# A change to a kernel

A Trainium2 kernel in raw Bass. Each change is traced through the code before it is run; then its result is given, and at the end why.

## The inputs

From the reference program:

~~~python
kernel_name = 'mk_flamingo_gated_d1_seqx_r4_39e51c'
~~~

The reference program's inputs, by name, type and shape:

~~~text
x: float32 [8, 256, 512]
ctx_2048: float32 [8, 256, 512]
g_xattn: float32 [1]
g_ffn: float32 [1]
L0_xattn_ssm_kernel: float32 [32, 512]
L0_xattn_D: float32 [32]
L0_ffn_gate_w: float32 [16, 512]
L0_ffn_w1: float32 [16, 352, 512]
L0_ffn_w2: float32 [16, 512, 352]
L0_ffn_w3: float32 [16, 352, 512]
L0_ffn_sw1: float32 [704, 512]
L0_ffn_sw2: float32 [512, 704]
L0_ffn_sw3: float32 [704, 512]
~~~

## The kernel

This version passes the check below. Parts that the changes do not touch are left out, as marked.

~~~python
# ... lines 1 to 4 stand in the diff
F32R = mybir.dt.float32r
BF16 = mybir.dt.bfloat16
I32 = mybir.dt.int32
U32 = mybir.dt.uint32
ALU = mybir.AluOpType
ACT = mybir.ActivationFunctionType
AX = mybir.AxisListType
P = 128
BATCH, HEADS, HD, L = 8, 32, 8, 512
ROWS = BATCH * HEADS * HD
TILES = ROWS // P
BLOCKS = L // P
# ... lines 17 to 22 left out
EXPERTS, INTER = 16, 352
SHARED = 2
W13 = BLOCKS * 2 * INTER
ICH = (INTER + P - 1) // P
IPAD = ICH * P
# ... lines 28 to 35 stand in the diff
STAGE = SHARED * WROW // TILES
EPS = 1e-5
# ... lines 38 to 43 stand in the diff
    def __add__(self, k):
        return At(self.b + k, self.a, self.i, self.n)
    def __sub__(self, k):
        return self + (-k)
    def __mul__(self, k):
        return At(self.b * k, self.a * k, self.i, self.n)
    def half(self):
        assert self.a % 2 == 0
        return At(self.b // 2, self.a // 2, self.i, self.n)
    @property
    def odd(self):
        assert self.a % 2 == 0
        return self.b % 2
    def within(self, low, high):
        ends = {low <= self.b < high, low <= self.b + self.a * (self.n - 1) < high}
        assert len(ends) == 1
        return ends.pop()
    @property
    def v(self):
        return self.b if self.i is None else self.i * self.a + self.b
def wait(eng, sem, count):
    count = count if isinstance(count, At) else At(count)
    if count.i is None and count.b <= 0:
        return
    assert count.b > 0
    eng.wait_ge(sem, count.v)
def view(ap, offset, dims):
    return bass.AP(ap.tensor, ap.offset + offset, [list(ap.ap[0])] + dims)
def program(nc, x, ctx_ext, conv_rows, conv_d, gates, gate_w, weights, out):
    ctx = ExitStack()
    with ctx:
        def sem(name):
            return ctx.enter_context(nc.semaphore(name))
        def sem2(name):
            return [sem(name + "0"), sem(name + "1")]
        def sb(name, shape, dt=F32, stack=ctx):
            return stack.enter_context(nc.sbuf_tensor(name, shape, dt))
# ... lines 81 to 92 stand in the diff
        bank = [ctx.enter_context(nc.psum_tensor(f"bank{n}", [P, 512], F32)) for n in range(8)]
        ps_conv = [[bank[0], bank[1]], [bank[2], bank[3]]]
        ps_o, ps_q, ps_t, ps_gate = bank[4], bank[5], bank[6], bank[7]
        ps_h, ps_ht, ps_y = [[bank[0], bank[1]], [bank[4], bank[5]]], bank[2], [bank[3], bank[7]]
        ps_rank, ps_total, ps_table = bank[4], bank[5], bank[7]
# ... lines 98 to 112 stand in the diff
        stage = sb2("stage", [P, STAGE], F32, one)
        toep_hi, toep_lo = sb2("toep_hi", [P, 2 * L], F32R, one), sb2("toep_lo", [P, 2 * L], F32R, one)
        tT = sb2("tT", [P, L], F32, one)
        t1 = sb2("t1", [P, L], F32, one)
        x2 = sb2("x2", [P, L], F32, one)
# ... lines 118 to 125 left out
        xn = sb2("xn", [P, L], F32, one)
        q = sb2("q", [P, BLOCKS * GROUPS * EXT], F32, one)
        prod = sb2("prod", [P, PRODROWS * P], F32, one)
        krow = sb("krow", [HEADS, 640], F32, one)
# ... lines 130 to 136 stand in the diff
        hT_hi = sb2("hT_hi", [P, IPAD], F32R)
        hT_lo = sb2("hT_lo", [P, IPAD], F32R)
        ys = sb2("ys", [P, L])
        w_hi = [sb("w_hi0", [P, WROW], F32R)]
        w_lo = [sb("w_lo0", [P, WROW], F32R)]
        route = ExitStack()
        io = sb("io", [P, P], F32, route)
        iob = sb("iob", [P, P], BF16, route)
        upper = sb("upper", [P, P], BF16, route)
        ones = sb("ones", [P, P], BF16, route)
# ... lines 147 to 166 left out
        field = sb("field", [P, 2 * TILES, FIELDS, SLOTS], BF16, route)
# ... lines 168 to 176 left out
        raw = sb("raw", [P, 2 * WROW])
        gates_in = sem("gates_in")
        consts_in, kpad_in, kpad_ok, kpad_out = sem("consts_in"), sem("kpad_in"), sem("kpad_ok"), sem("kpad_out")
        setup_dve, setup_pool, gate_tanh = sem("setup_dve"), sem("setup_pool"), sem("gate_tanh")
# ... lines 181 to 185 left out
        conv_ok, prod_ok, summed = sem("conv_ok"), sem("prod_ok"), sem("summed")
        x2_ok, stat2, std2, rstd2, t_ok = sem("x2_ok"), sem("stat2"), sem("std2"), sem("rstd2"), sem("t_ok")
        t_turned, tT_ok, gate_ok, logits_ok = sem("t_turned"), sem("tT_ok"), sem("gate_ok"), sem("logits_ok")
        shi_ok, slo_ok = sem("shi_ok"), sem("slo_ok")
        x2_out, t_out, tT_out = sem2("x2_out"), sem2("t_out"), sem2("tT_out")
# ... lines 191 to 206 stand in the diff
            for t in range(3):
                turn(At(t))
            n = (TILES - 4) // 2
            with eng.Fori(0, n) as i:
# ... lines 211 to 244 stand in the diff
            wait(eng, kvl2_ok, t)
            wait(eng, ctx_in[p], (t.half() + 1) * 16)
            g, hb = BLOCKS * 2, HD * BATCH
            eng.tensor_tensor(view(kv[:], 0, [[PAIRS * BATCH, g], [hb, 4], [1, hb]]),
# ... lines 249 to 251 left out
            eng.tensor_tensor(view(kv[:], 4 * hb, [[PAIRS * BATCH, g], [1, hb // 2]]),
                              view(cx[p][:], 0, [[EXT * BATCH, g], [1, hb // 2]]),
                              view(cx[p][:], hb // 2, [[EXT * BATCH, g], [1, hb // 2]]),
                              ALU.mult).then_inc(kv_ok, 1)
        def split_toep(eng, t):
# ... lines 257 to 274 stand in the diff
        def field_of(n_):
            return view(field[:], n_ * SLOTS, [[FIELDS * SLOTS, NK], [1, SLOTS]])
        @block.sync
        def _(sp):
# ... lines 279 to 307 left out
            for t in (At(0), At(1)):
                load(t, "xr")
# ... lines 310 to 316 stand in the diff
            def turn(t):
                first, ahead = t.within(0, 1), not t.within(TILES - 2, TILES)
# ... lines 319 to 337 left out
            with sp.Fori(0, n) as i:
                turn(At(1, 2, i, n))
# ... lines 340 to 370 stand in the diff
                for n_ in pieces:
# ... lines 372 to 408 stand in the diff
                act.activation(sd1[t.odd][:, 0:1], mv1[t.odd][:, 1:2], ACT.Sqrt, bias=small[:, 0:1]).then_inc(std1, 1)
            def std_x2(t):
                wait(act, stat2, (t + 1) * 2)
                act.activation(sd2[t.odd][:, 0:1], mv2[t.odd][:, 1:2], ACT.Sqrt, bias=small[:, 0:1]).then_inc(std2, 1)
            def norm_x(t):
# ... lines 414 to 416 left out
                act.activation(xn[p][:], xt[p][:], ACT.Identity, bias=mv1[p][:, 2:3],
                               scale=sd1[p][:, 1:2]).then_inc(xn_ok, 1)
# ... lines 419 to 457 left out
            def turn(t):
# ... lines 459 to 466 left out
                if not t.within(TILES - 1, TILES):
                    std_x(t + 1)
                    norm_x(t + 1)
                    q_copy(t + 1)
# ... lines 471 to 544 stand in the diff
            def stats(src, st, mv, ok, t):
                p = t.odd
                dve.bn_stats(st[p][:], src[p][:]).then_inc(ok, 1)
# ... lines 548 to 611 left out
            dve.memset(prod[0][:], 0.0).then_inc(setup_dve, 1)
            scale_x(At(0))
            dve.memset(prod[1][:], 0.0).then_inc(setup_dve, 1)
# ... lines 615 to 621 stand in the diff
                if not first:
                    residual(t - 1)
                if not first and not t.within(1, 2):
# ... lines 625 to 631 left out
                if not last:
                    scale_x(t + 1)
# ... lines 634 to 645 stand in the diff
            dve.wait_ge(slo_ok, TILES)
            dve.wait_ge(conv_ok, 8 * TILES)
# ... lines 648 to 690 stand in the diff
                ins.then_inc(rt, 1)
# ... lines 692 to 842 left out
            def tables():
# ... lines 844 to 854 left out
                did(dve.tensor_tensor(tab[:, 2, :], tab[:, 2, :], tab[:, 0, :], ALU.add))
                did(dve.tensor_tensor(sf[:, :, 2], tab[:, 3, :], tab[:, 4, :], ALU.add))
                chain()
# ... lines 858 to 864 stand in the diff
                    dve.wait_ge(r_const, 1)
                    dve.memset(texp[:, 0:1], -1.0).then_inc(rt, 1)
                    count[0] += 1
                    did(dve.tensor_scalar(tcmp[:, 0, 0:T_], io[:, 0:T_], float(P), None, ALU.mult))
                    pick_experts(range(T_))
                if u == 2:
                    masks()
                if u == 4:
                    rows_of_experts()
                if u == 5:
                    tiles_of_experts()
                if u == 6:
                    slots()
                if u == 7:
                    softmax_weights()
                if u == 8:
                    tiles_of_choices()
                    places(0)
                if u == 9:
                    places(1)
                    places(2)
                if u == 10:
                    places(3)
                if u == 11:
                    expert_of_tiles()
                if u == 12:
                    halves_of_tiles()
                if u == 13:
                    experts_behind()
                if u == 14:
# ... lines 895 to 901 stand in the diff
            def turn_rows(src, dst, ok):
                for c in range(BLOCKS):
                    last = pe.transpose(dst[:, c * P:(c + 1) * P], src[:, c * P:(c + 1) * P], ident[:])
                last.then_inc(ok, 1)
# ... lines 906 to 949 left out
            def turn(t):
# ... lines 951 to 963 left out
                if not last:
                    turn_q(t + 1)
                sum_rows(t, 2)
# ... lines 967 to 1046 stand in the diff
                        mm = pe.matmul(ps_table[:, 0:FIELDS * SLOTS], place[:, k, :],
# ... lines 1048 to 1054 stand in the diff
                      allow_small_or_imprecise_dtypes=True).then_inc(setup_pool, 1)
            pool.wait_ge(setup_pool, 1)
            pool.tensor_scalar(ident[:], slot_info[:, 0:P].bitcast(F32), 0.0, None, ALU.is_equal).then_inc(setup_pool, 1)
# ... lines 1058 to 1084 left out
            pool.iota(io[:], [[1, P]], base=0, channel_multiplier=0,
                      allow_small_or_imprecise_dtypes=True).then_inc(setup_pool, 1)
            pool.iota(place[:, 0, :], [[1, P]], base=0, channel_multiplier=-1,
                      allow_small_or_imprecise_dtypes=True).then_inc(setup_pool, 1)
            pool.iota(trow[:], [[0, 2], [1, TILES]], base=0, channel_multiplier=0,
                      allow_small_or_imprecise_dtypes=True).then_inc(setup_pool, 1)
# ... lines 1091 to 1157 stand in the diff
    from concourse.bass_utils import run_bass_kernel_spmd as run
    def a(name):
# ... lines 1160 to 1164 left out
    def up(w1, w3):
        w = np.stack([w1, w3], 1).reshape(-1, 2, INTER, BLOCKS, P)
        return w.transpose(0, 4, 3, 1, 2).reshape(-1, P, W13)
    def down(w2):
        w = np.zeros((w2.shape[0], IPAD, L), w2.dtype)
        w[:, :INTER] = w2.transpose(0, 2, 1)
        return w.reshape(-1, ICH, P, L).transpose(0, 2, 1, 3).reshape(-1, P, W2)
    sw1, sw3 = (a("L0_ffn_" + n).reshape(SHARED, INTER, L) for n in ("sw1", "sw3"))
    sw2 = a("L0_ffn_sw2").reshape(L, SHARED, INTER).transpose(1, 0, 2)
    routed = np.concatenate([up(a("L0_ffn_w1"), a("L0_ffn_w3")), down(a("L0_ffn_w2"))], 2)
    shared = np.concatenate([up(sw1, sw3), down(sw2)], 2)
    shared = shared.transpose(1, 0, 2).reshape(P, TILES, STAGE).transpose(1, 0, 2).reshape(SHARED * P, WROW)
# ... lines 1177 to 1188 left out
    aps = [nc.dram_tensor(k, v.shape, mybir.dt.from_np(v.dtype), kind="ExternalInput").ap() for k, v in arrays.items()]
    aps.append(nc.dram_tensor("out_0", (ROWS, L), F32, kind="ExternalOutput").ap())
# ... lines 1191 to 1193 left out
~~~

## The check

Each version is built for the chip and then run in the instruction-level simulator with its race detector on. The run must end, and the outputs must be finite and agree with the reference within bounds. A version can fail by a data race, a semaphore race, a deadlock, NaN or inf, wrong values, a read of memory that it has not written, or a refusal by the build. The simulator fills memory that was never written with NaN and refuses most reads of bytes that still belong to an earlier tile.

## Change 1, to the kernel above

~~~diff
--- before.py
+++ after.py
@@ -1,4 +1,5 @@
 from contextlib import ExitStack
+from dataclasses import dataclass
 import concourse.bass as bass
 from concourse import mybir
 F32 = mybir.dt.float32
@@ -28,8 +29,6 @@
 W2 = ICH * L
 WROW = W13 + W2
 HALF = W13 // 2
-W2_DVE = W13 + (ICH - 1) * L
-UNITS2 = SHARED * TILES
 SLOT_TILES = (2 * ROWS + EXPERTS * (P - 1)) // P
 SLOTS = SLOT_TILES + 1
 KV_DVE = 1280
@@ -38,6 +37,34 @@
 SKIP = 1 << 20
 INFO = 6
 FIELDS = 6
+LEAD = 11
+EVERY = 8
+@dataclass(frozen=True)
+class Unit:
+    n: int
+    routed: bool
+    i: int
+    half: int
+    o: int
+    @property
+    def last(self):
+        return self.routed or self.half == SHARED - 1
+def phase_two():
+    order, rest = [(False, j) for j in range(LEAD)], list(range(LEAD, TILES))
+    for s in range(SLOT_TILES):
+        order.append((True, s))
+        if s % EVERY == EVERY - 1 and rest:
+            order.append((False, rest.pop(0)))
+    assert not rest
+    units = []
+    for o, (routed, i) in enumerate(order):
+        for half in range(1 if routed else SHARED):
+            units.append(Unit(len(units), routed, i, half, o))
+    return order, units
+ORDER, UNITS = phase_two()
+FIRST_R = next(u.n for u in UNITS if u.routed)
+N_UNITS = len(UNITS)
+ROUTED_AT = {u.i: u.n for u in UNITS if u.routed}
 class At:
     def __init__(self, b, a=0, i=None, n=1):
         self.a, self.b, self.i, self.n = (a, b, i, n) if i is not None else (0, b, None, 1)
@@ -81,12 +108,10 @@
         def sb2(name, shape, dt=F32, stack=ctx):
             return [sb(name + "0", shape, dt, stack), sb(name + "1", shape, dt, stack)]
         kpad = nc.dram_tensor("kpad", (HEADS, 640), F32, kind="Internal").ap()
-        x2_rows = nc.dram_tensor("x2_rows", (ROWS, L), F32, kind="Internal").ap()
         t_rows = nc.dram_tensor("t_rows", (ROWS, L), F32, kind="Internal").ap()
         tT_rows = nc.dram_tensor("tT_rows", (ROWS, L), F32, kind="Internal").ap()
         toeplitz = bass.AP(kpad.tensor, 0, [[2 * 640, TILES], [1, P], [640, 2], [1, L]])
         x_t = x.rearrange("(t p) l -> t p l", p=P)
-        x2_t = x2_rows.rearrange("(t p) l -> t p l", p=P)
         t_t = t_rows.rearrange("(t p) l -> t p l", p=P)
         tT_t = tT_rows.rearrange("(t p) l -> t p l", p=P)
         out_t = out.rearrange("(t p) l -> t p l", p=P)
@@ -98,15 +123,14 @@
         ident = sb("ident", [P, P])
         small = sb("small", [P, 8])
         gts = sb("gts", [P, 2])
-        ahop, hop, phop = sb("ahop", [P, 7]), sb("hop", [P, 2]), sb("phop", [P, 5])
+        hop = sb("hop", [P, 2])
         gw = sb("gw", [P, BLOCKS * EXPERTS])
         shared_hi = sb("shared_hi", [P, SHARED * WROW], F32R)
         shared_lo = sb("shared_lo", [P, SHARED * WROW], F32R)
         logits = sb("logits", [P, TILES * EXPERTS])
         slot_info = sb("slot_info", [P, 3 * SLOTS], I32)
         tile_info = sb("tile_info", [P, INFO * SLOTS], I32)
-        gat_i = sb2("gat_i", [P, 3], I32)
-        sca_i = sb2("sca_i", [P, 3], I32)
+        own_row = sb("own_row", [P, TILES], I32)
         one = ExitStack()
         cx = sb2("cx", [P, BLOCKS * GROUPS * EXT], F32, one)
         toep = sb2("toep", [P, 2 * L], F32, one)
@@ -130,7 +154,6 @@
         drow = sb("drow", [HEADS, 1], F32, one)
         one.close()
         tn = sb2("tn", [P, L])
-        x2in = sb2("x2in", [P, L])
         tT_hi = sb2("tT_hi", [P, L], F32R)
         tT_lo = sb2("tT_lo", [P, L], F32R)
         hid = sb2("hid", [P, IPAD])
@@ -191,16 +214,15 @@
         rt, r_const, r_exp, r_count, r_table = sem("rt"), sem("r_const"), sem("r_exp"), sem("r_count"), sem("r_table")
         r_both, r_tiles, r_places, r_weights = sem("r_both"), sem("r_tiles"), sem("r_places"), sem("r_weights")
         r_fields, r_done = sem("r_fields"), sem("r_done")
-        tn_in, x2_in, row_in = sem2("tn_in"), sem2("x2_in"), sem2("row_in")
+        tn_in, row_in = sem2("tn_in"), sem2("row_in")
         tile_turned, tTh_ok, tTl_ok = sem("tile_turned"), sem("tTh_ok"), sem("tTl_ok")
         up_ok, silu_ok, hid_ok = sem("up_ok"), sem("silu_ok"), sem("hid_ok")
         hid_turned, hTh_ok, hTl_ok, down_ok = sem("hid_turned"), sem("hTh_ok"), sem("hTl_ok"), sem("down_ok")
-        y_ok, yr_ok, out_ok = sem("y_ok"), sem("yr_ok"), sem2("out_ok")
+        y_ok = sem("y_ok")
         raw_in = [sem2("rawA_in"), sem2("rawB_in"), sem2("rawC_in")]
-        hi2_ok, lo2_ok = sem("hi2_ok"), sem("lo2_ok")
         hi_ok = [sem("hiA_ok"), sem("hiB_ok"), sem("hiC_ok")]
         lo_ok = [sem("loA_ok"), sem("loB_ok"), sem("loC_ok")]
-        gidx_ok, sidx_ok, added, hid_zero = sem("gidx_ok"), sem("sidx_ok"), sem2("added"), sem("hid_zero")
+        added, hid_zero = sem2("added"), sem("hid_zero")
         PIECE = [(0, HALF), (HALF, W13), (W13, WROW)]
         block = ctx.enter_context(nc.Block())
         def pairs(eng, turn):
@@ -211,34 +233,39 @@
                 for o in (3, 4):
                     turn(At(o, 2, i, n))
             turn(At(TILES - 1))
-        LOOP2 = (16, 3)
-        LOOP3 = (6, 19)
-        LAST = SLOT_TILES + 3
         FREE_H = 8
-        def steps(eng, step, after=lambda u: None):
-            for u in range(-1, LOOP2[0]):
-                step(At(u))
-                after(u)
-            with eng.Fori(0, LOOP2[1]) as i:
-                for o in range(4):
-                    step(At(LOOP2[0] + o, 4, i, LOOP2[1]))
-            for u in range(LOOP2[0] + 4 * LOOP2[1], UNITS2 + LOOP3[0]):
-                step(At(u))
-            with eng.Fori(0, LOOP3[1]) as i:
-                for o in range(2):
-                    step(At(UNITS2 + LOOP3[0] + o, 2, i, LOOP3[1]))
-            for u in range(UNITS2 + LOOP3[0] + 2 * LOOP3[1], UNITS2 + LAST):
-                step(At(u))
-        def shared(u):
-            return u.within(0, UNITS2)
-        def routed(u):
-            return u.within(UNITS2, UNITS2 + SLOT_TILES)
-        def tile_of(u):
-            return u.half() if shared(u) else u - TILES
+        def unit(n):
+            return UNITS[n] if 0 <= n < N_UNITS else None
+        def fills_at(n):
+            u, out = unit(n), []
+            if n == 0:
+                out.append(2)
+            if u and u.last:
+                out.append(u.o + 3)
+            return [o for o in out if o < len(ORDER)]
+        def prepares_at(n):
+            u = unit(n)
+            out = [1] if n == 0 else [u.o + 2] if u and u.last else []
+            return [o for o in out if o < len(ORDER)]
+        def split_up_at(n):
+            u = unit(n)
+            if n == FIRST_R - 1:
+                return 0
+            return u.i + 1 if u and u.routed and u.i + 1 < SLOT_TILES else None
+        def split_down_at(n):
+            u = unit(n - 1)
+            return u.i if u and u.routed else None
+        def done_at(n):
+            u = unit(n - 3)
+            return u.o if u and u.last else None
+        def tn_count(o):
+            return 16 * sum(ORDER[k][0] == ORDER[o][0] for k in range(o % 2, o + 1, 2))
+        def last_unit(o):
+            return max((u.n for u in UNITS if u.o == o), default=-1)
         def half_of(eng, s):
-            return eng.value_load(tile_info[0:1, bass.ds(s.v * INFO + 2, 1)], min_val=0, max_val=WROW)
+            return eng.value_load(tile_info[0:1, s * INFO + 2:s * INFO + 3], min_val=0, max_val=WROW)
         def wait_raw(eng, n, s):
-            wait(eng, raw_in[n][(s - 1).odd], ((s + 1).half()) * 16 if not (s - 1).odd else (s.half() + 1) * 16)
+            eng.wait_ge(raw_in[n][(s - 1) % 2], 16 * ((s + 1) // 2 if s % 2 else s // 2 + 1))
         def form(eng, t):
             p = t.odd
             wait(eng, kvl_ok, t)
@@ -257,18 +284,10 @@
             p = t.odd
             wait(eng, toeph_ok, t + 1)
             eng.tensor_tensor(toep_lo[p][:], toep[p][:], toep_hi[p][:].bitcast(F32), ALU.subtract).then_inc(toepl_ok, 1)
-        def h_bank(u):
-            return ps_h[1 if u.within(FREE_H, UNITS2 + LAST) and u.odd else 0]
-        def y_bank(u):
-            return ps_y[0 if shared(u) else u.odd]
-        def turned_at(u):
-            if shared(u) and not u.odd:
-                return [u.half() + 1]
-            if u.within(UNITS2 - 1, UNITS2):
-                return [At(TILES + 1)]
-            if routed(u) and routed(u + 2):
-                return [tile_of(u + 2)]
-            return []
+        def h_bank(n):
+            return ps_h[1 if n >= FREE_H and n % 2 else 0]
+        def y_bank(o):
+            return ps_y[0 if o < LEAD else o % 2]
         R_PICK = 2 + 2 * TILES
         R_EXP = R_PICK + 7
         NK = 2 * TILES
@@ -310,7 +329,7 @@
                 load(t, "stage")
             def store(t, which):
                 p = t.odd
-                to, src, ready, done = {"x2": (x2_t, x2, x2_ok, x2_out), "t": (t_t, t1, t_ok, t_out),
+                to, src, ready, done = {"x2": (out_t, x2, x2_ok, x2_out), "t": (t_t, t1, t_ok, t_out),
                                         "tT": (tT_t, tT, tT_ok, tT_out)}[which]
                 wait(sp, ready, t + 1)
                 sp.dma_start(to[bass.ds(t.v, 1)].rearrange("x p c -> (x p) c"), src[p][:]).then_inc(done[p], 16)
@@ -340,31 +359,25 @@
                 turn(At(2, 2, i, n))
             for t in range(TILES - 3, TILES - 1):
                 turn(At(t))
-            def load_rows(j):
-                p = j.odd
-                wait(sp, tTl_ok, j - 1)
-                sp.dma_start(tn[p][:], tT_t[bass.ds(j.v, 1)].rearrange("x p c -> (x p) c")).then_inc(tn_in[p], 16)
-                wait(sp, y_ok, j - 1)
-                sp.dma_start(x2in[p][:], x2_t[bass.ds(j.v, 1)].rearrange("x p c -> (x p) c")).then_inc(x2_in[p], 16)
+            def load_rows(o):
+                routed, j = ORDER[o]
+                if not routed:
+                    wait(sp, tTl_ok, o - 1)
+                    sp.dma_start(tn[o % 2][:], tT_t[j]).then_inc(tn_in[o % 2], 16)
             sp.wait_ge(kv_ok, 2 * TILES)
             sp.wait_ge(toepl_ok, TILES)
             for p in (0, 1):
                 sp.wait_ge(tT_out[p], 16)
-                sp.wait_ge(x2_out[p], 16)
-            load_rows(At(0))
-            load_rows(At(1))
+            load_rows(0)
+            load_rows(1)
             turn(At(TILES - 1))
             for which in ("x2", "t", "tT"):
                 store(At(TILES - 1), which)
             for p in (0, 1):
                 for stored in (x2_out, t_out, tT_out):
                     sp.wait_ge(stored[p], 16 * TILES // 2)
-            def store_rows(j):
-                p = j.odd
-                wait(sp, y_ok, j + 1)
-                sp.dma_start(out_t[bass.ds(j.v, 1)].rearrange("x p c -> (x p) c"), ys[p][:]).then_inc(out_ok[p], 16)
             def info(s, field, most):
-                return sp.value_load(tile_info[0:1, bass.ds(s.v * INFO + field, 1)], min_val=0, max_val=most)
+                return sp.value_load(tile_info[0:1, s * INFO + field:s * INFO + field + 1], min_val=0, max_val=most)
             LAST_ROW = (EXPERTS - 1) * P
             def load_next(s, pieces):
                 row, new, half = info(s, 3, LAST_ROW), info(s, 4, 1), info(s, 5, WROW)
@@ -372,37 +385,31 @@
                     a, b = PIECE[n_]
                     wait_raw(sp, n_, s)
                     wait(sp, lo_ok[n_], s)
-                    if n_ == 2:
-                        wait(sp, lo2_ok, s)
                     sp.dma_start(raw[:, bass.ds(half + a, b - a)], weights[bass.ds(row, P), a:b],
-                                 cond=(new > 0)).then_inc(raw_in[n_][s.odd], 16)
-            def step(u):
-                if u.within(0, UNITS2 - 2 * 2) and u.odd:
-                    load_rows((u - 1).half() + 2)
-                if shared(u) and u.odd and shared(u - 3) and u.within(3, UNITS2):
-                    store_rows((u - 3).half())
-                if u.within(UNITS2 - 3, UNITS2 - 2):
+                                 cond=(new > 0)).then_inc(raw_in[n_][s % 2], 16)
+            for n in range(N_UNITS + 3):
+                u = unit(n)
+                for o in fills_at(n):
+                    load_rows(o)
+                if n == 16:
                     sp.wait_ge(r_done, 1)
-                    row = info(At(0), 0, LAST_ROW)
+                    row = info(0, 0, LAST_ROW)
                     for n_ in range(3):
                         a, b = PIECE[n_]
                         sp.dma_start(raw[:, a:b], weights[bass.ds(row, P), a:b]).then_inc(raw_in[n_][1], 16)
-                    load_next(At(0), (0, 1, 2))
-                if routed(u) and routed(u + 2):
-                    load_next(u + 1 - UNITS2, (0, 1))
-                if routed(u) and routed(u - 2):
-                    load_next(u - 1 - UNITS2, (2,))
-                if u.within(UNITS2 + 2, UNITS2 + 3):
-                    store_rows(At(TILES - 1))
-            steps(sp, step)
+                    load_next(0, (0, 1, 2))
+                if u and u.routed and u.i + 1 < SLOT_TILES - 1:
+                    load_next(u.i + 1, (0, 1))
+                if u and u.routed and 2 <= u.i:
+                    load_next(u.i - 1, (2,))
             for p in (0, 1):
-                sp.wait_ge(added[p], 16 * ((SLOT_TILES + 1 - p) // 2))
-                sp.wait_ge(out_ok[p], 16 * TILES // 2)
+                sp.wait_ge(added[p], 16 * ((len(ORDER) + 1 - p) // 2))
+                sp.wait_ge(x2_out[p], 16 * TILES // 2)
         @block.scalar
         def _(act):
             act.wait_ge(gates_in, 16)
             act.activation(small[:, 1:3], gts[:], ACT.Tanh).then_inc(gate_tanh, 1)
-            act.wait_ge(setup_dve, 3)
+            act.wait_ge(setup_dve, 2)
             act.activation(small[:, 3:4], small[:, 0:1], ACT.Sqrt)
             def std_x(t):
                 wait(act, stat1, (t + 1) * 2)
@@ -471,74 +478,67 @@
                 if not t.within(0, 1):
                     tT_copy(t - 1)
             pairs(act, turn)
-            def tile_hi(j):
-                if j.within(0, TILES):
-                    wait(act, tn_in[j.odd], (j.half() + 1) * 16)
-                    wait(act, up_ok, (j - 1) * 2)
-                    act.activation(tT_hi[j.odd][:], tn[j.odd][:], ACT.Copy).then_inc(tTh_ok, 1)
+            def tile_hi(o):
+                routed, i = ORDER[o]
+                if routed:
+                    act.wait_ge(tile_turned, i + 1)
+                    src = ps_t
                 else:
-                    wait(act, tile_turned, j - TILES + 1)
-                    act.activation(tT_hi[j.odd][:], ps_t[:], ACT.Copy).then_inc(tTh_ok, 1)
-            def step(u):
-                s = u - UNITS2
-                if routed(u - 3):
-                    v = u - 3
-                    wait(act, down_ok, v + 1)
-                    wait(act, added[v.odd], (v - UNITS2).half() * 16)
-                    wait(act, sidx_ok, v - UNITS2 + 1)
-                    if v.within(UNITS2, UNITS2 + 2):
-                        wait(act, out_ok[v.odd], 16 * TILES // 2)
-                    act.activation(ys[v.odd][:], y_bank(v)[:], ACT.Copy,
-                                   scale=sca_i[v.odd][:, 2:3].bitcast(F32)).then_inc(yr_ok, 1)
-                if routed(u + 1):
-                    v = u + 1
-                    half = half_of(act, v - UNITS2)
-                    for n_ in (0, 1):
-                        a, b = PIECE[n_]
-                        wait_raw(act, n_, v - UNITS2)
-                        wait(act, up_ok, v - 1)
-                        c = 1 + n_ + 2 * v.odd
-                        act.activation(ahop[:, c:c + 1], ahop[:, 0:1], ACT.Copy)
-                        act.activation(w_hi[v.odd][:, a:b], raw[:, bass.ds(half + a, b - a)],
-                                       ACT.Copy).then_inc(hi_ok[n_], 1)
-                if routed(u - 1):
-                    v = u - 1
-                    half = half_of(act, v - UNITS2)
-                    wait_raw(act, 2, v - UNITS2)
-                    wait(act, down_ok, v - 1)
-                    c = 5 + v.odd
-                    act.activation(ahop[:, c:c + 1], ahop[:, 0:1], ACT.Copy)
-                    act.activation(w_hi[v.odd][:, W13:W2_DVE], raw[:, bass.ds(half + W13, W2_DVE - W13)],
-                                   ACT.Copy).then_inc(hi_ok[2], 1)
-                if shared(u) or routed(u):
-                    wait(act, hid_turned, u - 1)
-                    if shared(u) and u.within(0, 2):
-                        wait(act, hid_zero, 2)
-                    wait(act, up_ok, u + 1)
-                    act.activation(hid[u.odd][:, 0:INTER], h_bank(u)[0][:, 0:INTER], ACT.Silu).then_inc(silu_ok, 1)
-                v = u - 1
-                if shared(v) or routed(v):
-                    wait(act, down_ok, v - 1)
-                    wait(act, hid_turned, v + 1)
-                    act.activation(hT_hi[v.odd][:], ps_ht[:, 0:IPAD], ACT.Copy).then_inc(hTh_ok, 1)
-                for j in turned_at(u):
-                    tile_hi(j)
-            tile_hi(At(0))
+                    act.wait_ge(tn_in[o % 2], tn_count(o))
+                    wait(act, up_ok, last_unit(o - 2) + 1)
+                    src = tn[o % 2]
+                act.activation(tT_hi[o % 2][:], src[:], ACT.Copy).then_inc(tTh_ok, 1)
+            tile_hi(0)
             std_x2(At(TILES - 1))
             act.activation(small[:, 4:5], small[:, 0:1], ACT.Silu)
             norm_x2(At(TILES - 1))
-            def after(u):
-                if u == 0:
+            def weigh_out(o):
+                routed, i = ORDER[o]
+                act.wait_ge(down_ok, last_unit(o) + 1)
+                wait(act, added[o % 2], o // 2 * 16)
+                by = slot_info[:, 3 * i + 2:3 * i + 3].bitcast(F32) if routed else small[:, 2:3]
+                act.activation(ys[o % 2][:], y_bank(o)[:], ACT.Copy, scale=by).then_inc(y_ok, 1)
+            for n in range(N_UNITS + 3):
+                if (o := done_at(n)) is not None:
+                    weigh_out(o)
+                if (s := split_up_at(n)) is not None:
+                    half = half_of(act, s)
+                    for n_ in (0, 1):
+                        a, b = PIECE[n_]
+                        wait_raw(act, n_, s)
+                        if s >= 2:
+                            act.wait_ge(up_ok, ROUTED_AT[s - 2] + 1)
+                        act.activation(w_hi[s % 2][:, a:b], raw[:, bass.ds(half + a, b - a)],
+                                       ACT.Copy).then_inc(hi_ok[n_], 1)
+                if (s := split_down_at(n)) is not None:
+                    half = half_of(act, s)
+                    wait_raw(act, 2, s)
+                    if s >= 2:
+                        act.wait_ge(down_ok, ROUTED_AT[s - 2] + 1)
+                    act.activation(w_hi[s % 2][:, W13:WROW], raw[:, bass.ds(half + W13, W2)],
+                                   ACT.Copy).then_inc(hi_ok[2], 1)
+                if unit(n):
+                    wait(act, hid_turned, n - 1)
+                    if n < 2:
+                        act.wait_ge(hid_zero, 2)
+                    act.wait_ge(up_ok, n + 1)
+                    act.activation(hid[n % 2][:, 0:INTER], h_bank(n)[0][:, 0:INTER], ACT.Silu).then_inc(silu_ok, 1)
+                if unit(n - 1):
+                    m = n - 1
+                    wait(act, down_ok, m - 1)
+                    act.wait_ge(hid_turned, m + 1)
+                    act.activation(hT_hi[m % 2][:], ps_ht[:, 0:IPAD], ACT.Copy).then_inc(hTh_ok, 1)
+                for o in prepares_at(n):
+                    tile_hi(o)
+                if n == 0:
                     tT_copy(At(TILES - 1))
-                if u == 4:
+                if n == 4:
                     act.wait_ge(rt, R_EXP)
                     act.activation(lex[:], lex[:], ACT.Exp).then_inc(r_exp, 1)
-            steps(act, step, after)
         @block.vector
         def _(dve):
             dve.memset(krow[:], 0.0).then_inc(setup_dve, 1)
             dve.memset(small[:, 0:1], EPS).then_inc(setup_dve, 1)
-            dve.memset(ahop[:], 0.0).then_inc(setup_dve, 1)
             dve.memset(hop[:], 0.0).then_inc(setup_dve, 1)
             dve.wait_ge(kpad_in, 32)
             dve.tensor_tensor(krow[:, P - 1:P], krow[:, P - 1:P], drow[:], ALU.add).then_inc(kpad_ok, 1)
@@ -615,7 +615,7 @@
             split_kv(At(0))
             split_toep(dve, At(0))
             dve.wait_ge(gate_tanh, 1)
-            dve.wait_ge(setup_dve, 6)
+            dve.wait_ge(setup_dve, 5)
             def turn(t):
                 first, last = t.within(0, 1), t.within(TILES - 1, TILES)
                 products(t, 0)
@@ -634,12 +634,12 @@
                     split_kv(t + 1)
                 products(t, 3)
             pairs(dve, turn)
-            def tile_lo(j):
-                wait(dve, tTh_ok, j + 1)
-                src = tn[j.odd] if j.within(0, TILES) else ps_t
-                dve.tensor_tensor(tT_lo[j.odd][:], src[:], tT_hi[j.odd][:].bitcast(F32),
+            def tile_lo(o):
+                dve.wait_ge(tTh_ok, o + 1)
+                src = ps_t if ORDER[o][0] else tn[o % 2]
+                dve.tensor_tensor(tT_lo[o % 2][:], src[:], tT_hi[o % 2][:].bitcast(F32),
                                   ALU.subtract).then_inc(tTl_ok, 1)
-            tile_lo(At(0))
+            tile_lo(0)
             logits_copy(At(TILES - 2))
             residual(At(TILES - 1))
             scale_x2(At(TILES - 1))
@@ -648,43 +648,6 @@
             dve.memset(hid[0][:, INTER:IPAD], 0.0).then_inc(hid_zero, 1)
             dve.memset(hid[1][:, INTER:IPAD], 0.0).then_inc(hid_zero, 1)
             dve.wait_ge(hid_zero, 2)
-            def step(u):
-                if routed(u + 1):
-                    v = u + 1
-                    half = half_of(dve, v - UNITS2)
-                    for n_ in (0, 1):
-                        a, b = PIECE[n_]
-                        wait(dve, hi_ok[n_], v - UNITS2 + 1)
-                        dve.tensor_tensor(w_lo[v.odd][:, a:b], raw[:, bass.ds(half + a, b - a)],
-                                          w_hi[v.odd][:, a:b].bitcast(F32), ALU.subtract).then_inc(lo_ok[n_], 1)
-                if routed(u - 1):
-                    v = u - 1
-                    half = half_of(dve, v - UNITS2)
-                    wait_raw(dve, 2, v - UNITS2)
-                    wait(dve, down_ok, v - 1)
-                    dve.tensor_scalar(w_hi[v.odd][:, W2_DVE:WROW], raw[:, bass.ds(half + W2_DVE, WROW - W2_DVE)], 1.0,
-                                      None, ALU.mult).then_inc(hi2_ok, 1)
-                    wait(dve, hi2_ok, v - UNITS2 + 1)
-                    dve.tensor_tensor(w_lo[v.odd][:, W2_DVE:WROW], raw[:, bass.ds(half + W2_DVE, WROW - W2_DVE)],
-                                      w_hi[v.odd][:, W2_DVE:WROW].bitcast(F32), ALU.subtract).then_inc(lo2_ok, 1)
-                if shared(u) or routed(u):
-                    wait(dve, silu_ok, u + 1)
-                    dve.tensor_tensor(hid[u.odd][:, 0:INTER], hid[u.odd][:, 0:INTER], h_bank(u)[1][:, 0:INTER],
-                                      ALU.mult).then_inc(hid_ok, 1)
-                v = u - 1
-                if shared(v) or routed(v):
-                    wait(dve, hTh_ok, v + 1)
-                    dve.tensor_tensor(hT_lo[v.odd][:], ps_ht[:, 0:IPAD], hT_hi[v.odd][:].bitcast(F32),
-                                      ALU.subtract).then_inc(hTl_ok, 1)
-                for j in turned_at(u):
-                    tile_lo(j)
-                if u.within(3, UNITS2 + 2) and u.odd:
-                    j = (u - 3).half()
-                    wait(dve, x2_in[j.odd], (j.half() + 1) * 16)
-                    wait(dve, out_ok[j.odd], j.half() * 16)
-                    wait(dve, down_ok, (j + 1) * 2)
-                    dve.scalar_tensor_tensor(ys[j.odd][:], y_bank(j * 2)[:], small[:, 2:3], x2in[j.odd][:],
-                                             ALU.mult, ALU.add).then_inc(y_ok, 1)
             count = [0]
             def did(ins):
                 count[0] += 1
@@ -858,7 +821,7 @@
                 did(dve.tensor_copy(si[:, :, 1], tab[:, 2, :]))
                 chain()
                 dve.tensor_copy(hop[:, 1:2], hop[:, 0:1]).then_inc(r_done, 1)
-            def after(u):
+            def route(u):
                 if u == 1:
                     logits_copy(At(TILES - 1))
                     dve.wait_ge(logits_ok, TILES)
@@ -895,7 +858,31 @@
                     next_experts()
                 if u == 15:
                     tables()
-            steps(dve, step, after)
+            for n in range(N_UNITS + 3):
+                if (s := split_up_at(n)) is not None:
+                    half = half_of(dve, s)
+                    for n_ in (0, 1):
+                        a, b = PIECE[n_]
+                        dve.wait_ge(hi_ok[n_], s + 1)
+                        dve.tensor_tensor(w_lo[s % 2][:, a:b], raw[:, bass.ds(half + a, b - a)],
+                                          w_hi[s % 2][:, a:b].bitcast(F32), ALU.subtract).then_inc(lo_ok[n_], 1)
+                if (s := split_down_at(n)) is not None:
+                    half = half_of(dve, s)
+                    dve.wait_ge(hi_ok[2], s + 1)
+                    dve.tensor_tensor(w_lo[s % 2][:, W13:WROW], raw[:, bass.ds(half + W13, W2)],
+                                      w_hi[s % 2][:, W13:WROW].bitcast(F32), ALU.subtract).then_inc(lo_ok[2], 1)
+                if unit(n):
+                    dve.wait_ge(silu_ok, n + 1)
+                    dve.tensor_tensor(hid[n % 2][:, 0:INTER], hid[n % 2][:, 0:INTER], h_bank(n)[1][:, 0:INTER],
+                                      ALU.mult).then_inc(hid_ok, 1)
+                if unit(n - 1):
+                    m = n - 1
+                    dve.wait_ge(hTh_ok, m + 1)
+                    dve.tensor_tensor(hT_lo[m % 2][:], ps_ht[:, 0:IPAD], hT_hi[m % 2][:].bitcast(F32),
+                                      ALU.subtract).then_inc(hTl_ok, 1)
+                for o in prepares_at(n):
+                    tile_lo(o)
+                route(n)
         @block.tensor
         def _(pe):
             pe.wait_ge(setup_pool, 2)
@@ -967,80 +954,74 @@
             pairs(pe, turn)
             gate(At(TILES - 2))
             sum_rows(At(TILES - 1), 3)
-            def turn_tile(j):
-                wait(pe, row_in[j.odd], ((j - TILES).half() + 1) * 16)
-                wait(pe, tTl_ok, j)
-                turn_rows(tn[j.odd], ps_t, tile_turned)
+            def turn_tile(o):
+                pe.wait_ge(row_in[o % 2], tn_count(o))
+                wait(pe, tTl_ok, o)
+                turn_rows(tn[o % 2], ps_t, tile_turned)
             def parts(hi, lo, whi, wlo):
                 return (hi, whi), (hi, wlo), (lo, whi)
             def up(u):
-                j = tile_of(u)
-                wait(pe, hid_ok, u if u.within(0, FREE_H + 1) else u - 1)
-                if shared(u):
-                    whi, wlo, o = shared_hi, shared_lo, u.odd * WROW
-                    wait(pe, slo_ok, TILES)
+                n = u.n
+                wait(pe, hid_ok, n if n <= FREE_H else n - 1)
+                if u.routed:
+                    whi, wlo, f0 = w_hi[u.i % 2], w_lo[u.i % 2], 0
+                    pe.wait_ge(lo_ok[0], u.i + 1)
+                    pe.wait_ge(lo_ok[1], u.i + 1)
                 else:
-                    whi, wlo, o = w_hi[u.odd], w_lo[u.odd], 0
-                    wait(pe, lo_ok[0], u - UNITS2 + 1)
-                    wait(pe, lo_ok[1], u - UNITS2 + 1)
-                wait(pe, tTl_ok, j + 1)
+                    whi, wlo, f0 = shared_hi, shared_lo, u.half * WROW
+                    pe.wait_ge(slo_ok, TILES)
+                pe.wait_ge(tTl_ok, u.o + 1)
                 for c in range(BLOCKS):
-                    for k, (a, w) in enumerate(parts(tT_hi[j.odd], tT_lo[j.odd], whi, wlo)):
-                        for n_, dst in enumerate(h_bank(u)):
-                            f = o + (c * 2 + n_) * INTER
+                    for k, (a, w) in enumerate(parts(tT_hi[u.o % 2], tT_lo[u.o % 2], whi, wlo)):
+                        for n_, dst in enumerate(h_bank(n)):
+                            f = f0 + (c * 2 + n_) * INTER
                             mm = pe.matmul(dst[:, 0:INTER], a[:, c * P:(c + 1) * P], w[:, f:f + INTER],
                                            start=(c == 0 and k == 0), stop=(c == BLOCKS - 1 and k == 2))
                 mm.then_inc(up_ok, 1)
-            def turn_hidden(u):
-                wait(pe, hTl_ok, u)
-                wait(pe, hid_ok, u + 1)
+            def turn_hidden(n):
+                wait(pe, hTl_ok, n)
+                pe.wait_ge(hid_ok, n + 1)
                 for c in range(ICH):
-                    last = pe.transpose(ps_ht[:, c * P:(c + 1) * P], hid[u.odd][:, c * P:(c + 1) * P], ident[:])
+                    last = pe.transpose(ps_ht[:, c * P:(c + 1) * P], hid[n % 2][:, c * P:(c + 1) * P], ident[:])
                 last.then_inc(hid_turned, 1)
             def down(u):
-                if shared(u):
-                    whi, wlo, o = shared_hi, shared_lo, u.odd * WROW + W13
-                    if not u.odd:
-                        wait(pe, y_ok, u.half())
-                    first, last = not u.odd, bool(u.odd)
+                n = u.n
+                if u.routed:
+                    whi, wlo, f0 = w_hi[u.i % 2], w_lo[u.i % 2], W13
+                    pe.wait_ge(lo_ok[2], u.i + 1)
                 else:
-                    whi, wlo, o = w_hi[u.odd], w_lo[u.odd], W13
-                    if u.within(UNITS2, UNITS2 + 2):
-                        wait(pe, y_ok, TILES)
-                    wait(pe, yr_ok, u - UNITS2 - 1)
-                    wait(pe, lo_ok[2], u - UNITS2 + 1)
-                    wait(pe, lo2_ok, u - UNITS2 + 1)
-                    first = last = True
-                wait(pe, hTl_ok, u + 1)
+                    whi, wlo, f0 = shared_hi, shared_lo, u.half * WROW + W13
+                if u.routed or u.half == 0:
+                    wait(pe, y_ok, u.o if u.o <= LEAD else u.o - 1)
+                first, last = u.routed or u.half == 0, u.last
+                pe.wait_ge(hTl_ok, n + 1)
                 for c in range(ICH):
-                    for k, (a, w) in enumerate(parts(hT_hi[u.odd], hT_lo[u.odd], whi, wlo)):
-                        mm = pe.matmul(y_bank(u)[:], a[:, c * P:(c + 1) * P], w[:, o + c * L:o + (c + 1) * L],
+                    for k, (a, w) in enumerate(parts(hT_hi[n % 2], hT_lo[n % 2], whi, wlo)):
+                        mm = pe.matmul(y_bank(u.o)[:], a[:, c * P:(c + 1) * P], w[:, f0 + c * L:f0 + (c + 1) * L],
                                        start=(first and c == 0 and k == 0), stop=(last and c == ICH - 1 and k == 2))
                 mm.then_inc(down_ok, 1)
-            def step(u):
-                if shared(u) or routed(u):
-                    up(u)
-                if shared(u - 1) or routed(u - 1):
-                    turn_hidden(u - 1)
-                for j in turned_at(u):
-                    if not j.within(0, TILES):
-                        turn_tile(j)
-                if shared(u - 2) or routed(u - 2):
-                    down(u - 2)
-            def after(u):
-                if u == 0:
+            for n in range(N_UNITS + 3):
+                if unit(n):
+                    up(unit(n))
+                if unit(n - 1):
+                    turn_hidden(n - 1)
+                for o in prepares_at(n):
+                    if ORDER[o][0]:
+                        turn_tile(o)
+                if unit(n - 2):
+                    down(unit(n - 2))
+                if n == 0:
                     turn_t(At(TILES - 1))
-                if u == 1:
+                if n == 1:
                     gate(At(TILES - 1))
-                if u == 3:
+                if n == 3:
                     pe.wait_ge(r_both, 1)
                     pe.wait_ge(x2_ok, TILES)
                     pe.wait_ge(q_ok, 2 * TILES)
-                    n = TILES * EXPERTS
                     flat = both[:].rearrange("p t e -> p (t e)")
-                    pe.matmul(ps_rank[:, 0:n], upper[:], flat, start=True, stop=True)
-                    pe.matmul(ps_total[:, 0:n], ones[:], flat, start=True, stop=True).then_inc(r_count, 1)
-                if u == 14:
+                    pe.matmul(ps_rank[:, 0:TILES * EXPERTS], upper[:], flat, start=True, stop=True)
+                    pe.matmul(ps_total[:, 0:TILES * EXPERTS], ones[:], flat, start=True, stop=True).then_inc(r_count, 1)
+                if n == 14:
                     pe.wait_ge(r_fields, FIELDS - 1)
                     pe.wait_ge(r_places, 4)
                     for k in range(2 * TILES):
@@ -1048,7 +1029,6 @@
                                        field[:, k, :, :].rearrange("p f s -> p (f s)"),
                                        start=(k == 0), stop=(k == 2 * TILES - 1))
                     mm.then_inc(r_table, 1)
-            steps(pe, step, after)
         @block.gpsimd
         def _(pool):
             pool.iota(slot_info[:, 0:P].bitcast(F32), [[1, P]], base=0, channel_multiplier=-1,
@@ -1091,67 +1071,42 @@
             pool.iota(prow[:], [[0, 2 * TILES]], base=0, channel_multiplier=1,
                       allow_small_or_imprecise_dtypes=True).then_inc(setup_pool, 1)
             pool.memset(ones[:], 1.0).then_inc(setup_pool, 1)
-            pool.memset(phop[:], 0.0).then_inc(setup_pool, 1)
-            pool.wait_ge(setup_pool, 8)
+            pool.wait_ge(setup_pool, 7)
             pool.tensor_copy(iob[:], io[:]).then_inc(setup_pool, 1)
             pool.tensor_scalar(upper[:], place[:, 0, :], 0.0, None, ALU.is_gt).then_inc(setup_pool, 1)
-            pool.wait_ge(setup_pool, 10)
-            pool.memset(phop[:, 1:2], 0.0).then_inc(r_const, 1)
-            def hold(n):
-                pool.tensor_tensor(phop[:, n:n + 1], phop[:, 0:1], phop[:, 0:1], ALU.add)
-            def gather(s):
-                p = s.odd
-                if s.within(0, 2):
-                    wait(pool, tTl_ok, s + TILES - 1)
-                wait(pool, tile_turned, s - 1)
-                wait(pool, row_in[p], s.half() * 16)
-                pool.tensor_copy(gat_i[p][:], slot_info[:, bass.ds(s.v * 3, 3)]).then_inc(gidx_ok, 1)
-                wait(pool, gidx_ok, s + 1)
-                hold(1 + p)
-                pool.indirect_dma_start(out=tn[p][:], out_offset=None, in_=t_rows,
-                                        in_offset=bass.IndirectOffsetOnAxis(ap=gat_i[p][:, 0:1], axis=0),
-                                        bounds_check=ROWS - 1, oob_is_err=False).then_inc(row_in[p], 16)
-            def scatter(s):
-                p = s.odd
-                if s.within(0, 1):
-                    for k in (0, 1):
-                        pool.wait_ge(out_ok[k], 16 * TILES // 2)
-                wait(pool, yr_ok, s + 1)
-                prev = s - 1
-                if not s.within(0, 1):
-                    wait(pool, added[prev.odd], (prev.half() + 1) * 16)
-                hold(3 + p)
-                pool.indirect_dma_start(out=out, out_offset=bass.IndirectOffsetOnAxis(ap=sca_i[p][:, 1:2], axis=0),
-                                        in_=ys[p][:], in_offset=None, bounds_check=ROWS - 1, oob_is_err=False,
-                                        compute_op=ALU.add).then_inc(added[p], 16)
-            def scatter_index(s):
-                p = s.odd
-                wait(pool, added[p], s.half() * 16)
-                pool.tensor_copy(sca_i[p][:], slot_info[:, bass.ds(s.v * 3, 3)]).then_inc(sidx_ok, 1)
-            def step(u):
-                s = u - UNITS2
-                if routed(u + 3):
-                    if s.within(-3, -2):
-                        pool.wait_ge(r_done, 1)
-                    gather(s + 3)
-                if routed(u - 3):
-                    scatter(s - 3)
-                if routed(u - 2):
-                    scatter_index(s - 2)
-                if routed(u - 1):
-                    v = u - 1
-                    half = half_of(pool, v - UNITS2)
-                    wait(pool, hi_ok[2], v - UNITS2 + 1)
-                    pool.tensor_tensor(w_lo[v.odd][:, W13:W2_DVE], raw[:, bass.ds(half + W13, W2_DVE - W13)],
-                                       w_hi[v.odd][:, W13:W2_DVE].bitcast(F32), ALU.subtract).then_inc(lo_ok[2], 1)
-            def after(u):
-                if u == 0:
+            pool.wait_ge(setup_pool, 9)
+            pool.iota(own_row[:], [[P, TILES]], base=0, channel_multiplier=1).then_inc(r_const, 1)
+            pool.wait_ge(r_const, 1)
+            def gather(o):
+                routed, i = ORDER[o]
+                if not routed:
+                    return
+                if i == 0:
+                    pool.wait_ge(r_done, 1)
+                wait(pool, tTl_ok, o - 1)
+                pool.indirect_dma_start(out=tn[o % 2][:], out_offset=None, in_=t_rows,
+                                        in_offset=bass.IndirectOffsetOnAxis(ap=slot_info[:, 3 * i:3 * i + 1], axis=0),
+                                        bounds_check=ROWS - 1, oob_is_err=False).then_inc(row_in[o % 2], 16)
+            def add_out(o):
+                routed, i = ORDER[o]
+                rows = slot_info[:, 3 * i + 1:3 * i + 2] if routed else own_row[:, i:i + 1]
+                pool.wait_ge(y_ok, o + 1)
+                if o > 0:
+                    pool.wait_ge(added[(o - 1) % 2], ((o - 1) // 2 + 1) * 16)
+                pool.indirect_dma_start(out=out, out_offset=bass.IndirectOffsetOnAxis(ap=rows, axis=0),
+                                        in_=ys[o % 2][:], in_offset=None, bounds_check=ROWS - 1, oob_is_err=False,
+                                        compute_op=ALU.add).then_inc(added[o % 2], 16)
+            for n in range(N_UNITS + 3):
+                for o in fills_at(n):
+                    gather(o)
+                if (o := done_at(n)) is not None:
+                    add_out(o)
+                if n == 8:
                     pool.wait_ge(r_tiles, 1)
                     pool.wait_ge(r_weights, 1)
                     for n_, what in enumerate((trow[:], prow[:], wpart[:, 0, :], wpart[:, 1, :], wpart[:, 2, :])):
                         pool.tensor_tensor(field_of(n_ if n_ < 2 else n_ + 1), field_of(2),
                                            view(what, 0, [[1, NK], [0, SLOTS]]), ALU.mult).then_inc(r_fields, 1)
-            steps(pool, step, after)
 def kernel(**inputs):
     import numpy as np
     import concourse.bacc as bacc
~~~

### Trace

1. The diff in its own order:
- Header: adds `dataclass`, drops `W2_DVE` and `UNITS2`, and adds `LEAD`, `EVERY`, `Unit`, `phase_two`, `ORDER` and `UNITS`.
- DRAM: `x2_rows` goes, and x2 is stored straight into `out_t`.
- SBUF: `ahop`, `phop`, `gat_i`, `sca_i` and `x2in` go; `own_row` (I32, 16 columns) arrives.
- Semaphores: `x2_in`, `yr_ok`, `out_ok`, `hi2_ok`, `lo2_ok`, `gidx_ok` and `sidx_ok` go; `y_ok` now belongs to ACT.
- Helpers: phase two is unrolled over `n`; `h_bank` and `y_bank` become static.
- SP: `load_rows`, `load_next`, no `store_rows`, r_done wait at n=16.
- ACT: `tile_hi`, `weigh_out`, whole W2 hi split. DVE: whole W2 lo split, `route`. PE: `up`, `down`, `turn_tile`. Pool: `own_row`, `gather`, `add_out`, field products at n=8.
- Counts: setup_dve 3→2 and 6→5; setup_pool 8→7 and 10→9.

2. Schedule numbers. ROWS=2048, TILES=16, SLOT_TILES=6128//128=47. Shared tiles 0..10 take o=0..10. Routed s=0..7 take o=11..18 and tile 11 takes o=19. Later insertions follow s=15,23,31,39, at o=28,37,46,55. That empties the five in `rest`, so the assert holds. len(ORDER)=63, N_UNITS=32+47=79, FIRST_R=22. o=18 is unit 29, o=19 is units 30 and 31, o=20 is unit 32.

3. Setup counts. DVE increments for krow, small, hop, prod0 and prod1: 5, matching `wait_ge(setup_dve, 5)`. EPS is second, so ACT's 2 covers it. Pool: slot_info, ident, io, place, trow, prow, ones = 7, then iob and upper = 9. `own_row` follows that wait and raises r_const, so DVE's r_const 1 still stands for all the constants. Omitted lines may hold other waits.

4. Does moving x2 into `out` race with the accumulates? SP stores x2 into `out_t`, and `add_out(0)` names no x2_out wait. SP waits for all stores (`x2_out, t_out, tT_out` at 128) before its loop. `load_rows(2)` comes at n=0, after that. ACT runs `tile_hi(2)` at n=1, waiting tn_in[0] ≥ tn_count(2)=32, which needs that load. `weigh_out(0)` is at ACT n=4, and Pool waits y_ok 1. All x2 stores have landed by then. Later accumulates each wait for the preceding `added` at its full count; the Trainium skill's DMA page says the full completion semaphore is the ordering to rely on. Rows of `own_row` are 128*i+p, unique within one DMA.

5. SBUF aliasing after `x2in` leaves. The later buffers slide 4096 bytes down. tn is at relative 0..4096, tT_hi to 8192, tT_lo to 12288, hid to 15360, hT_hi to 18432, hT_lo to 21504, ys to 25600. cx plus the 8192-byte toep pair already fill at least the first 8192 bytes. SP waits kv_ok 32 and toepl_ok 16 before the first loads, and ACT waits tn_in before writing tT_hi. tT_lo follows tTh_ok; its new place was hit by tT_hi before, after the same loads. hid can reach stage, but its memset follows slo_ok 16 and conv_ok 128. hT and ys writes follow hid_ok. The w buffers are first written at n=21, after the stores.
The route buffers also slide, starting near 60416. Their phase-one neighbours and Pool's preceding waits are in omitted lines, so that overlap is not settled here.

6. tn with two producers. At o=11, `gather` is in fills_at(17), since unit 17 ends o=8. It waits r_done and tTl_ok 10, so tile 9, the last user of tn[1], is split. PE's `turn_tile(11)` at n=19 waits row_in[1] ≥ 16. At o=19, tn_count counts shared 1,3,5,7,9,19 = 96, and SP has made exactly six loads on tn_in[1]. tTl_ok 18 orders that load after gather 17 was consumed. These counts agree.

7. tT_hi reuse. Shared tiles wait `last_unit(o - 2) + 1` on up_ok. Routed ones wait only tile_turned. PE issues `up` of unit o-2's last half before `turn_tile(o)`, and the skill's TensorE page says matmuls complete in program order, so tile_turned covers the reads. ps_t is reused only after tTl_ok o. Closed.

8. PSUM. o≤10 uses bank 3, and each half-0 `down` waits y_ok o. o=11 uses bank 7 and waits 11. o=12 uses bank 3 and waits 11, meaning o=10 is drained. o=19 uses bank 7 and waits 18, meaning o=17 is drained. o=20 waits 19. The table read in bank 7 ends in route(15), long before `down` of unit 22 at PE n=24. Two-half groups set start only on half 0, and no other `down` cuts in. The h banks: n=9 first takes 4/5 after hid_ok 8; n=10 returns to 0/1 after hid_ok 9, which includes unit 8.

9. Weight splitting. split_up(0) is at n=21, split_up(8) at n=29, and `up(32)` waits lo_ok ≥ 9. Steps 30 and 31 split nothing upward. split_down(7) is at n=30 and split_down(8) at n=33, before `down(32)` at PE n=34. Reuse waits on up_ok and down_ok use ROUTED_AT[s-2]+1. wait_raw: s=0 wants raw_in[1]=16, s=1 wants raw_in[0]=16, s=2 wants raw_in[1]=32. load_next covers s=0..45 for all pieces. Removing lo2_ok is sound because lo_ok[2] now covers all of W2.

10. Are table reads ordered on ACT? `half_of` at n=21 precedes its raw wait. ACT n=17 needed hid_turned 17, hence DVE's hid_ok 17, issued after route(15) on the FIFO Vector engine. tile_info and slot_info are complete. Pool waits r_done itself. The routed scale reads column 3i+2, the scatter reads 3i+1 and the gather reads 3i, the fields the copied `gat_i` and `sca_i` exposed.

11. Deadlock. Could Pool at n=8 wait on something that waits on Pool? It needs y_ok 3 (ACT n=8, PE n=7), r_weights (route(7)) and r_tiles (route(8)). PE needs r_fields 5 only at n=14. ACT n=12 needs added[0]=32, issued by Pool before its n=8 block. ACT n=14 needs add_out(3), which needs route(7) and route(8) beyond that. SP's r_done wait at n=16 comes after load_rows(10) at n=15, and `route(15)` needs no later load. For routed o, `weigh_out(o-2)` lies at ACT step at most n+1, while `down` is at PE step n+2. No cycle.

12. Operands and values. ACT copies bank to ys with a [P,1] fp32 scale; Pool touches SBUF and DRAM only. small[:,2:3] is the same gate as before, so out = x2 + gate·shared + routed. The y_ok count is one per o, 63 in total; final added waits are 16·32 and 16·31, matching even and odd o. The removed hops carried no data that anything printed uses. Same-engine reads of `small` on ACT lie behind the DVE round trip through gate_tanh.

13. Weighing. No printed fault remains. The riskiest new access is the accumulate into `out` over x2 stores; it is closed by SP's `sp.wait_ge(stored[p], 16 * TILES // 2)` before load 2 and ACT's tn_in wait at n=1. The residual doubt is the shifted route region against omitted Pool waits, and any omitted setup counts. The forecast is a pass.

Verdict before the run: it passes the check (chance of passing: 82 in 100).

### Result

The version passed the check. It also gave the right result on a Trainium2 chip.

## Why change 1 passed

A near version deadlocked:

~~~text
DeadlockException: Deadlock detected!
simulate(): machine quiescent with 7 timeline(s) still parked — deadlock:
  Core 0: DVE waits for ACT, ACT waits for PE, PE waits for PL, PL waits for DVE.
  The program has branches, so an instruction said to be still to come may never run.
  Core 0: DVE is stuck at I-9381 (TensorTensor, kernel.py:638): tTh_ok (Sem164) is 9 and must be >= 10. ACT I-5885 (Activation, kernel.py:488) would add 1, but ACT is stuck at it; 53 more instructions would add to it.
[cut]
~~~

From that version to this one:

~~~diff
--- before.py
+++ after.py
@@ -38,6 +38,6 @@
 INFO = 6
 FIELDS = 6
-LEAD = 9
-EVERY = 6
+LEAD = 11
+EVERY = 8
 @dataclass(frozen=True)
 class Unit:
@@ -215,5 +215,5 @@
         r_both, r_tiles, r_places, r_weights = sem("r_both"), sem("r_tiles"), sem("r_places"), sem("r_weights")
         r_fields, r_done = sem("r_fields"), sem("r_done")
-        tn_in = sem2("tn_in")
+        tn_in, row_in = sem2("tn_in"), sem2("row_in")
         tile_turned, tTh_ok, tTl_ok = sem("tile_turned"), sem("tTh_ok"), sem("tTl_ok")
         up_ok, silu_ok, hid_ok = sem("up_ok"), sem("silu_ok"), sem("hid_ok")
@@ -259,4 +259,6 @@
             u = unit(n - 3)
             return u.o if u and u.last else None
+        def tn_count(o):
+            return 16 * sum(ORDER[k][0] == ORDER[o][0] for k in range(o % 2, o + 1, 2))
         def last_unit(o):
             return max((u.n for u in UNITS if u.o == o), default=-1)
@@ -390,5 +392,5 @@
                 for o in fills_at(n):
                     load_rows(o)
-                if n == FIRST_R - 3:
+                if n == 16:
                     sp.wait_ge(r_done, 1)
                     row = info(0, 0, LAST_ROW)
@@ -483,5 +485,5 @@
                     src = ps_t
                 else:
-                    act.wait_ge(tn_in[o % 2], (o // 2 + 1) * 16)
+                    act.wait_ge(tn_in[o % 2], tn_count(o))
                     wait(act, up_ok, last_unit(o - 2) + 1)
                     src = tn[o % 2]
@@ -954,5 +956,5 @@
             sum_rows(At(TILES - 1), 3)
             def turn_tile(o):
-                wait(pe, tn_in[o % 2], (o // 2 + 1) * 16)
+                pe.wait_ge(row_in[o % 2], tn_count(o))
                 wait(pe, tTl_ok, o)
                 turn_rows(tn[o % 2], ps_t, tile_turned)
@@ -1085,5 +1087,5 @@
                 pool.indirect_dma_start(out=tn[o % 2][:], out_offset=None, in_=t_rows,
                                         in_offset=bass.IndirectOffsetOnAxis(ap=slot_info[:, 3 * i:3 * i + 1], axis=0),
-                                        bounds_check=ROWS - 1, oob_is_err=False).then_inc(tn_in[o % 2], 16)
+                                        bounds_check=ROWS - 1, oob_is_err=False).then_inc(row_in[o % 2], 16)
             def add_out(o):
                 routed, i = ORDER[o]
~~~

The easiest place to break is the first routed tile. Pool's `gather` executes `pool.wait_ge(r_done, 1)`, and DVE raises `r_done` only in `tables()`, called by `route(15)`. In each DVE step `route(n)` comes after `tile_lo(o)`, so no routed tile may be prepared at n=15 or earlier.

`LEAD = 11` keeps this. The first routed tile is o=11, prepared at n=19, when unit 19 ends o=9. DVE has passed `route(15)` by then, and tiles prepared up to n=15 go only to o=9, which is shared here and filled by SP from `tT_t`.

In the near version `LEAD = 9` makes o=9 the first routed tile, still prepared at n=15. DVE sits in `tile_lo(9)` on `tTh_ok` 10, as the message prints (9, needs 10). ACT's `tile_hi(9)` needs `tile_turned`. PE's `turn_tile(9)` needs the gather. The gather needs `r_done`, which lies behind DVE's own wait. That is the printed ring DVE, ACT, PE, PL, DVE; the message names only DVE's and ACT's instructions, so the PE and Pool waits are likely ones.

The rule comes from the code and the message: an engine may not wait, earlier in its own stream, for something that depends on its own later increment.

The trace in hindsight. The forecast was right. Step 6 came nearest to the deciding point: the gather of o=11 at n=17 waits for `r_done`, and `turn_tile(11)` is at n=19. Step 10 placed `route(15)` before `hid_ok` 17. Step 11, the deadlock step, tested Pool at n=8 and SP's `r_done` wait, but never traced gather, turn, `tile_hi` and `tile_lo` back to `route(15)`, so the margin of 19 over 15 stayed unstated. Step 3's possible other setup waits and step 5's shifted route region rested on left-out lines. Step 8's end of the bank 7 read depends on a partly printed `tables()`. The simulator pass settles these doubts for the checker, and the chip run gave the right result.

To carry over. When a change reorders work so that units depending on a computed table follow a fixed lead, compare the step where each engine first waits on that table's chain with the step where the producing engine issues it, counting the order inside the step.
